# A change to a kernel

A Trainium2 kernel in Tile for eight cores. Each change is traced through the code before it is run; then its result is given, and at the end why.

## The inputs

From the reference program:

~~~python
kernel_name = 'mk_flamingo_gated_d2_seqx_r4_c6ae40'
~~~

The reference program's inputs, by name, type and shape, before any split over the cores:

~~~text
x: bfloat16 [16, 128, 512]
ctx_512: bfloat16 [16, 128, 128]
g_xattn: bfloat16 [2]
g_ffn: bfloat16 [2]
L0_xattn_Wq: bfloat16 [2048, 512]
L0_xattn_w_kc_q: bfloat16 [16, 128, 384]
L0_xattn_w_kc_kv: bfloat16 [16, 128, 128]
L0_xattn_W_qr: bfloat16 [16, 384, 64]
L0_xattn_W_kr: bfloat16 [16, 128, 64]
L0_xattn_Wo: bfloat16 [512, 2048]
L0_ffn_Wr: bfloat16 [512, 8]
L0_ffn_br: bfloat16 [8]
L0_ffn_W1: bfloat16 [512, 2048]
L0_ffn_b1: bfloat16 [2048]
L0_ffn_W2: bfloat16 [2048, 512]
L0_ffn_b2: bfloat16 [512]
L0_ffn_A1: bfloat16 [8, 16, 512]
L0_ffn_B1: bfloat16 [8, 2048, 16]
L0_ffn_A2: bfloat16 [8, 16, 2048]
L0_ffn_B2: bfloat16 [8, 512, 16]
L1_xattn_Wq: bfloat16 [512, 512]
L1_xattn_Wkv_expand: bfloat16 [1024, 128]
L1_xattn_Wout: bfloat16 [512, 512]
L1_ffn_U: bfloat16 [8, 512, 64]
L1_ffn_V: bfloat16 [8, 64, 512]
L1_ffn_W1: bfloat16 [512, 512]
L1_ffn_b1: bfloat16 [512]
L1_ffn_W2: bfloat16 [512, 8]
L1_ffn_b2: bfloat16 [8]
~~~

## The kernel

This version passes the check below. Parts that the changes do not touch are left out, as marked.

~~~python
import ml_dtypes
import numpy as np
import concourse.bass as bass
import concourse.tile as tile
from concourse import mybir
BF = mybir.dt.bfloat16
F32 = mybir.dt.float32
F16 = mybir.dt.float16
I32 = mybir.dt.int32
U32 = mybir.dt.uint32
ALU = mybir.AluOpType
ACT = mybir.ActivationFunctionType
AX = mybir.AxisListType
ALL8 = ("core_a", "core_b", "hbm")
QUAD = ("core_a", "core_b")
GROUPS = [list(range(8))]
def input_shard_spec():
    return {
        "x": (ALL8, None, None),
        "ctx_512": (ALL8, None, None),
        "L0_xattn_Wq": (ALL8, None),
        "L0_xattn_w_kc_q": (ALL8, None, None),
# ... lines 23 to 35 left out
def _const_full():
    ident = np.eye(128, dtype=np.float32)
    sel = np.zeros((128, 4, 128), np.float32)
    for p in range(128):
        if p % 32 < 4:
            sel[p, p % 32, :] = 1.0
    neg = np.where(np.arange(128)[:, None] >= np.arange(128)[None, :], 0.0, -1e30)
    iota = np.tile(np.arange(8, dtype=np.float32), (128, 2))
    return np.concatenate(
        [ident, sel.reshape(128, 512), neg, neg.T, iota], axis=1
    ).astype(ml_dtypes.bfloat16)
def _rope():
    inv = 1.0 / 10000.0 ** (np.arange(0, 128, 2, dtype=np.float32) / 128)
    fr = np.arange(128, dtype=np.float32)[:, None] * inv[None, :]
    sin = np.repeat(np.sin(fr), 2, axis=-1)
    cos = np.repeat(np.cos(fr), 2, axis=-1)
    sin = np.concatenate([-sin[:, :64], sin[:, 64:]], axis=1)
    return np.concatenate([cos, sin], axis=1).astype(np.float32)
class Op:
    def __init__(self, eng, calls, reads, writes, dur, table=None):
        self.eng, self.calls, self.reads, self.writes = eng, calls, reads, writes
        self.dur, self.table = dur, table
        self.deps, self.users, self.slots = {}, [], []
def _region(ap):
    pairs = ap.ap
    ps = pairs[0][0]
    lo = ap.offset % ps if ps else 0
    hi = lo + sum(st * (n - 1) for st, n in pairs[1:]) + 1
    plo = ap.offset // ps if ps else 0
    return ap.tensor.name, lo, hi, plo, plo + pairs[0][1]
def _free(ap):
    n = 1
    for _, k in ap.ap[1:]:
        n *= k
    return n
def _overlap(a, b):
    return a[1] < b[2] and b[1] < a[2] and a[3] < b[4] and b[3] < a[4]
class Recorder:
    def __init__(self):
        self.on, self.ops, self.slot_of, self.caps, self.avail = False, [], {}, {}, {}
    def engine(self, real, name):
        rec = self
        class Proxy:
            def __getattr__(self, method):
                fn = getattr(real, method)
                def call(*args, **kwargs):
                    if rec.on:
                        return rec.add(name, method, fn, args, kwargs)
                    return fn(*args, **kwargs)
                return call
        return Proxy()
    def tile(self, t, key, cap):
        self.slot_of[t[:].tensor.name] = key
        self.caps[key] = cap
        return t
    def add(self, eng, method, fn, args, kwargs):
        aps = [a for a in args if isinstance(a, bass.AP)]
        writes = [_region(aps[0])]
        reads = [_region(a) for a in aps[1:]]
# ... lines 95 to 104 left out
        if eng == "PE":
            n = _free(aps[2]) if method == "matmul" else 128
            dur = max(25.0, n / 1.95 + 2.5)
            k = aps[1].ap[0][1]
            if method == "matmul" and k in (32, 64):
                dur *= 0.55
        elif eng == "ACT":
            dur = 52 + 0.833 * n
            func = args[2] if method == "activation" else None
            table = {ACT.Exp: "exp", ACT.Gelu_apprx_tanh: "gelu", ACT.Tanh: "gelu"}.get(func)
        elif eng == "POOL":
            dur = 505.0 if method == "tensor_tensor" else 100.0
        elif method == "reciprocal":
            dur = 50 + 8.0 * n
        elif method in ("tensor_copy", "tensor_scalar"):
            dur = 65 + (1.04 if wide and psum else 0.52 if wide or psum else 0.26) * n
            if len(aps) > 2:
                dur += 60
        else:
            dur = 65 + (1.04 if wide or psum else 0.52) * n
        last = self.ops[-1] if self.ops else None
        if eng == "PE" and last is not None and last.eng == "PE" and last.writes[0][0] == writes[0][0] and last.dur < 520 and not self.fence:
            last.calls.append((fn, args, kwargs))
            last.reads += reads
            last.writes += writes
            last.dur += dur
            return
        self.fence = False
        self.ops.append(Op(eng, [(fn, args, kwargs)], reads, writes, dur, table))
    def special(self, fn, reads, writes, dur, delay):
        op = Op("POOL", [(fn, (), {})], [_region(a) for a in reads], [_region(a) for a in writes], dur)
        op.delay = delay
        self.ops.append(op)
    def graph(self):
        writers, readers, chain = {}, {}, {}
        first, group = {}, {}
        for i, op in enumerate(self.ops):
            op.idx = i
            lat = {}
            def dep(j, extra):
                if j != i:
                    lat[j] = max(lat.get(j, 0), extra)
            for r in op.reads:
                for j, w in writers.get(r[0], ()):
                    if _overlap(r, w):
                        dep(j, 1)
            for w in op.writes:
                for j, v in writers.get(w[0], ()):
                    if _overlap(w, v):
                        dep(j, 1)
                for j, v in readers.get(w[0], ()):
                    if _overlap(w, v):
                        dep(j, 1)
                if op.eng == "PE":
                    if w[0] in chain:
                        dep(chain[w[0]], 0)
                    chain[w[0]] = i
            for r in op.reads:
                readers.setdefault(r[0], []).append((i, r))
            for w in op.writes:
                writers.setdefault(w[0], []).append((i, w))
            op.deps = lat
            for j in lat:
                self.ops[j].users.append(i)
            for t in {w[0] for w in op.writes}:
                if t in self.slot_of and t not in first:
                    first[t] = i
        for t, i in first.items():
            if self.slot_of[t] not in ("P:sc", "P:pt"):
                continue
            mine = [j for j in range(i + 1, len(self.ops)) if self.ops[j].eng == "PE" and self.ops[j].writes[0][0] == t]
            inner = {j for j, op in enumerate(self.ops) if any(r[0] == t for r in op.reads + op.writes)}
            if t in self.early:
                mine = mine[:1]
            for j in mine:
                for k, e in list(self.ops[j].deps.items()):
                    if k not in inner and k < i and k not in self.ops[i].deps:
                        self.ops[i].deps[k] = e
                        self.ops[k].users.append(i)
        self.first = first
        self.last = {}
        for i, op in enumerate(self.ops):
            for reg in op.reads + op.writes:
                if reg[0] in self.slot_of:
                    self.last.setdefault(reg[0], set()).add(i)
    def latency(self, a, b):
        if a.eng == b.eng:
            return 0.0 if a.eng == "PE" else 127.0
        return 190.0
    def order(self, pairs, jitter=None):
        ops = self.ops
        rank = [0.0] * len(ops)
        for i in range(len(ops) - 1, -1, -1):
            op = ops[i]
            best = 0.0
            for j in op.users:
                best = max(best, rank[j] + self.latency(op, ops[j]))
            rank[i] = best + op.dur + getattr(op, "delay", 0.0)
            if jitter:
                rank[i] *= jitter[i]
        need = [[] for _ in ops]
        for t, i in self.first.items():
            need[i].append(t)
        pend = {t: len(v) for t, v in self.last.items()}
        uses = [[] for _ in ops]
        for t, v in self.last.items():
            for i in v:
                uses[i].append(t)
        free = {k: [0.0] * c for k, c in self.caps.items()}
        for t in self.last:
            if t not in self.first:
                free[self.slot_of[t]].pop()
        eng = {}
        table = None
        end, start = {}, {}
        left = {i: len(op.deps) for i, op in enumerate(ops)}
        ready = {i for i, n in left.items() if n == 0}
        rel = {t: 0.0 for t in pend}
        reserved = {}
        def est(i):
            op = ops[i]
            t = eng.get(op.eng, 0.0)
            for j in op.deps:
                t = max(t, end[j] + getattr(ops[j], "delay", 0.0) + (self.latency(ops[j], op) if op.deps[j] else 0.0))
            for r in op.reads:
                t = max(t, self.avail.get(r[0], 0.0))
            for name in need[i]:
                key = self.slot_of[name]
                mate = pairs.get(name)
                if name in reserved:
                    t = max(t, reserved[name])
                    continue
                k = 2 if mate else 1
                f = sorted(free[key])
                if len(f) < k:
                    return None
                t = max(t, f[k - 1] + 190.0)
            return t
        while ready:
            cand = [(est(i), i) for i in ready]
            cand = [(t, i) for t, i in cand if t is not None]
            assert cand, [(i, ops[i].eng, ops[i].writes[0], need[i]) for i in ready]
            t0, i0 = min(cand)
            e0 = ops[i0].eng
            slack = 60.0 if e0 != "PE" else 30.0
            best = max((rank[i], i) for t, i in cand if ops[i].eng == e0 and t <= t0 + slack)[1]
            op = ops[best]
            t = est(best)
# ... lines 253 to 268 left out
            eng[op.eng] = end[best]
            for name in uses[best]:
                rel[name] = max(rel[name], end[best])
                pend[name] -= 1
                if pend[name] == 0:
                    free[self.slot_of[name]].append(rel[name])
            ready.discard(best)
            for j in op.users:
                left[j] -= 1
                if left[j] == 0:
                    ready.add(j)
        assert len(start) == len(ops)
        self.start, self.end = start, end
        return sorted(start, key=lambda i: (start[i], i)), max(end.values())
    def issue(self, order):
        self.on = False
        for i in order:
            for fn, args, kwargs in self.ops[i].calls:
                fn(*args, **kwargs)
def kernel(tc, ins, outs):
    nc = tc.nc
    out = outs[0]
    SP = nc.sync
    rec = Recorder()
    PE, DVE = rec.engine(nc.tensor, "PE"), rec.engine(nc.vector, "DVE")
    ACTE, POOL = rec.engine(nc.scalar, "ACT"), rec.engine(nc.gpsimd, "POOL")
    pools = [
        tc.sbuf_pool(name="w", bufs=1),
        tc.sbuf_pool(name="a", bufs=2),
        tc.sbuf_pool(name="s", bufs=4),
# ... lines 299 to 303 left out
    class Slots:
        def __init__(self, pool, bufs):
            self.pool, self.bufs = pool, bufs
        def tile(self, shape, dt, name, tag=None):
            return rec.tile(self.pool.tile(shape, dt, name=name, tag=tag or name), "S:" + (tag or name), self.bufs)
    ap_, sp = Slots(ap0, 2), Slots(sp0, 4)
    def mm(o, l, r, start, stop):
        PE.matmul(o, l, r, start=start, stop=stop, skip_group_check=True)
    def W(shape, name, dt=BF):
        return wp.tile(shape, dt, name=name)
    xp = [rec.tile(pac.tile([128, 512], F32, name=f"xp{b}"), f"P:xp{b}", 1) for b in range(2)]
    def SC():
        return rec.tile(psc.tile([128, 8, 128], F32, name="sc"), "P:sc", 2)
    def PT(dt=F32):
        return rec.tile(pst.tile([128, 512 if dt is F32 else 1024], dt, name="pt"), "P:pt", 2)
    def copy(eng, o, i):
        if eng is ACTE:
            ACTE.copy(o, i)
        else:
            eng.tensor_copy(o, i)
    cst = W([128, 912], "cst")
    crow = W([1, 128], "crow")
    rope = W([128, 256], "rope", F32)
    cst_d = nc.inline_tensor(_const_full(), name="cst_d")
    rope_d = nc.inline_tensor(_rope(), name="rope_d")
    ident = cst[:, 0:128]
    sel = cst[:, 128:640].rearrange("p (i c) -> p i c", i=4)
    neg = cst[:, 640:768]
    negT = cst[:, 768:896]
    iota8 = cst[:, 896:912].rearrange("p (k e) -> p k e", k=2)
    wkcq = W([128, 2, 384], "wkcq")
    wqr = W([128, 2, 3, 64], "wqr")
    wq = W([128, 2, 512], "wq")
    x_sb = W([128, 2, 512], "x_sb")
    ctx = W([128, 2, 128], "ctx")
    wkr = W([128, 16, 64], "wkr")
    wo = W([128, 4, 256], "wo")
    wkckv = W([128, 2, 128], "wkckv")
    g_sb = W([128, 4], "g_sb")
    tanh_g = W([128, 4], "tanh_g", F32)
    SP.dma_start(wkcq[:], ins["L0_xattn_w_kc_q"][:, :, :].rearrange("h k q -> k h q"))
    ACTE.dma_start(cst[:, 0:128], cst_d[:, 0:128])
    ACTE.dma_start(wqr[:], ins["L0_xattn_W_qr"][:, :, :].rearrange("h (t p) r -> p h t r", p=128))
    SP.dma_start(wq[:], ins["L0_xattn_Wq"][:, :].rearrange("(h k) d -> k h d", h=2))
    ACTE.dma_start(wo[:], ins["L0_xattn_Wo"][:, :].rearrange("(t p) k -> p t k", p=128))
    SP.dma_start(wkckv[:], ins["L0_xattn_w_kc_kv"][:, :, :].rearrange("h k c -> k h c"))
    SP.dma_start(g_sb[:, 0:2], ins["g_xattn"][:].partition_broadcast(128))
    SP.dma_start(g_sb[:, 2:4], ins["g_ffn"][:].partition_broadcast(128))
    SP.dma_start(x_sb[:], ins["x"][:, :, :].rearrange("b t d -> t b d"))
    SP.dma_start(ctx[:], ins["ctx_512"][:, :, :].rearrange("b t d -> t b d"))
    SP.dma_start(rope[:], rope_d[:])
    SP.dma_start(wkr[:], ins["L0_xattn_W_kr"][:, :, :].rearrange("h d r -> d h r"))
    SP.dma_start(cst[:, 128:912], cst_d[:, 128:912])
    POOL.memset(crow[:], 1.0)
    ident16 = W([128, 128], "ident16", F16)
    DVE.tensor_copy(ident16[:], ident)
    mhalf = W([128, 1], "mhalf", F32)
    DVE.memset(mhalf[:], -0.5)
    a1s = W([128, 128], "a1s")
    b1s = W([128, 2, 8, 16], "b1s")
    a2s = W([128, 256], "a2s")
    b2s = W([64, 8, 16], "b2s")
    SP.dma_start(a1s[:], ins["L0_ffn_A1"][:, :, :].rearrange("e r d -> (e r) d"))
    for j in range(2):
        SP.dma_start(
            b1s[:, j],
            ins["L0_ffn_B1"][:, j * 128 : j * 128 + 128, :].rearrange("e p r -> p e r"),
        )
    SP.dma_start(a2s[:], ins["L0_ffn_A2"][:, :, :].rearrange("e r f -> (e r) f"))
    SP.dma_start(b2s[:], ins["L0_ffn_B2"][:, :, :].rearrange("e d r -> d e r"))
    wr = W([128, 4, 8], "wr")
    SP.dma_start(wr[:], ins["L0_ffn_Wr"][:, :].rearrange("(t p) e -> p t e", p=128))
    brow = W([1, 16], "brow")
    SP.dma_start(brow[:, 0:8], ins["L0_ffn_br"][:].unsqueeze(0))
    SP.dma_start(brow[:, 8:16], ins["L1_ffn_b2"][:].unsqueeze(0))
    wq1s = W([128, 2, 128], "wq1s")
    wkvs = W([128, 128], "wkvs")
    wouts = W([128, 2, 128], "wouts")
    vs = W([128, 2, 128], "vs")
    us = W([128, 2, 2, 64], "us")
# ... lines 384 to 389 left out
    w1 = W([128, 4, 2048], "w1")
    w2 = W([128, 16, 512], "w2")
    for t in range(4):
        SP.dma_start(w1[:, t], ins["L0_ffn_W1"][t * 128 : t * 128 + 128, :])
    b1pad = W([128, 128], "b1pad")
    b1pad1 = W([32, 128], "b1pad1")
    POOL.memset(b1pad[:], 0.0)
    POOL.memset(b1pad1[:], 0.0)
    b1v = ins["L0_ffn_b1"][:].rearrange("(g i p) -> g i p", g=4, i=4)
    for g in range(4):
        SP.dma_start(b1pad[32 * g : 32 * g + 4, :], b1v[g])
    SP.dma_start(b1pad1[0:4, :], ins["L1_ffn_b1"][:].rearrange("(i p) -> i p", i=4))
    b2bc = W([128, 512], "b2bc")
    SP.dma_start(b2bc[:], ins["L0_ffn_b2"][:].partition_broadcast(128))
    for t in range(4):
        SP.dma_start(
            w2[:, 4 * t : 4 * t + 4],
            ins["L0_ffn_W2"][t * 512 : t * 512 + 512, :].rearrange("(i p) d -> p i d", p=128),
        )
    w1b = W([128, 4, 512], "w1b")
    w2b = W([128, 4, 8], "w2b")
    SP.dma_start(w1b[:], ins["L1_ffn_W1"][:, :].rearrange("(t p) e -> p t e", p=128))
    SP.dma_start(w2b[:], ins["L1_ffn_W2"][:, :].rearrange("(t p) e -> p t e", p=128))
    g1m, g1 = W([128, 512], "g1m", F16), W([128, 8, 512], "g1", F16)
    g2m, g2 = W([128, 1024], "g2m", F16), W([128, 8, 1024], "g2", F16)
    g3m, g3 = W([128, 704], "g3m"), W([128, 8, 704], "g3")
    g4m, g4 = W([128, 1152], "g4m"), W([128, 8, 1152], "g4")
    y_sb = [W([128, 512], f"y{b}") for b in range(2)]
    y_all = [g2[:, :, b * 512 : b * 512 + 512].bitcast(BF) for b in range(2)]
    ones_col = W([128, 1], "ones_col")
    DVE.memset(ones_col[:], 1.0)
    ones_sq = W([128, 128], "ones_sq")
    POOL.memset(ones_sq[:], 1.0)
    ones_row = crow[:]
    def gather_all(pairs, stream=None):
        with tc.collective(replica_groups=GROUPS, shared_outs=[d for d, _ in pairs], sems=len(pairs), stream=stream) as cc:
            incs = []
            for sem, (dst, src) in zip(cc.sems, pairs):
                incs.append(cc.remote_dma_broadcast_einops(dst, src, remote_sem=sem, repeat="R p f -> S p R f"))
            for sem, inc, (dst, src) in zip(cc.sems, incs, pairs):
                cc.wait_inc(sem, inc, acquire=[dst])
    def l1_weights():
        pt = PT(BF)
        for s, src in enumerate((wq1s, wouts, vs)):
            for j in range(2):
                o = s * 256 + j * 128
                PE.transpose(pt[:, o : o + 128], src[:, j], ident)
        for j in range(2):
            PE.transpose(pt[:, 768 + j * 128 : 896 + j * 128], us[:, j].rearrange("d k r -> d (k r)"), ident)
        copy(DVE, g4m[:, 0:256], pt[:, 0:256])
        DVE.tensor_scalar(g4m[:, 256:512], pt[:, 256:512], tanh_g[:, 1:2], None, ALU.mult)
        copy(ACTE, g4m[:, 512:768], pt[:, 512:768])
        ACTE.activation(g4m[:, 768:1024], pt[:, 768:1024], ACT.Identity, scale=tanh_g[:, 3:4])
        pt = PT(BF)
        PE.transpose(pt[:, 0:128], wkvs[:], ident)
        copy(DVE, g4m[:, 1024:1152], pt[:, 0:128])
        rec.special(lambda: gather_all([(g4[:], g4m[:])], stream="l1"), [g4m[:]], [g4[:]], 500.0, 9500.0)
    def layernorm(xin):
        st = sp.tile([128, 6], F32, name="st")
        mv = sp.tile([128, 2], F32, name="mv")
        rs = sp.tile([128, 1], F32, name="rs")
        DVE.bn_stats(st[:], xin)
        DVE.bn_aggr(mv[:], st[:])
        ve = sp.tile([128, 1], F32, name="ve")
        DVE.tensor_scalar(ve[:], mv[:, 1:2], 1e-5, None, ALU.add)
        POOL.tensor_tensor(rs[:], ve[:], mhalf[:], ALU.pow)
        xn = ap_.tile([128, 512], F16, name="xn")
        DVE.tensor_scalar(xn[:], xin, mv[:, 0:1], rs[:], ALU.subtract, ALU.mult)
        return xn
    def transposed(xn):
        pt = PT(F16)
        for t in range(4):
            PE.transpose(pt[:, t * 128 : t * 128 + 128], xn[:, t * 128 : t * 128 + 128], ident16[:])
        xnT = ap_.tile([128, 4, 128], F16, name="xnT")
        copy(DVE, xnT[:], pt[:, 0:512].rearrange("p (t c) -> p t c", t=4))
        return xnT
    kvr, kT0, ctxT, xnT0 = [], [], [], []
    nms = []
# ... lines 468 to 471 left out
    def rope_kv(b):
        kv = ctx[:, b]
        t1 = ap_.tile([128, 128], F32, name="rp1")
        t2 = ap_.tile([128, 128], F32, name="rp2")
        kr = W([128, 128], f"kvrope{b}", F16)
        DVE.tensor_tensor(t1[:], kv, rope[:, 0:128], ALU.mult)
        DVE.tensor_tensor(t2[:, 0:64], ctx[:, b, 64:128], rope[:, 128:192], ALU.mult)
        DVE.tensor_tensor(t2[:, 64:128], ctx[:, b, 0:64], rope[:, 192:256], ALU.mult)
        DVE.tensor_tensor(kr[:], t1[:], t2[:], ALU.add)
        kvr.append(kr)
    def keys(b):
        pt = PT(F16)
        PE.transpose(pt[:, 0:128], kvr[b][:], ident16[:])
        krT = W([128, 128], f"krT{b}", F16)
        copy(DVE, krT[:], pt[:, 0:128])
        pt = PT(BF)
        PE.transpose(pt[:, 0:128], ctx[:, b], ident)
        cxT = W([128, 128], f"cxT{b}")
        copy(ACTE, cxT[:], pt[:, 0:128])
        ctxT.append(cxT)
        kt = W([128, 8, 128], f"kT0_{b}", F16)
        pk = SC()
        for R in range(8):
            mm(pk[:, R], wkr[:, 2 * R : 2 * R + 2].rearrange("p h r -> p (h r)"), krT[:], start=(R % 4 == 0), stop=True)
        copy(DVE, kt[:, 0:4], pk[:, 0:4])
        copy(ACTE, kt[:, 4:8], pk[:, 4:8])
        kT0.append(kt)
    heads = []
    def softmax_T(b, layer, score_ops, scoreT_ops):
        DT = F16 if layer == 0 else BF
        nm = nms[layer][b]
        for half in range(2):
            yield f"s{half}"
            t = SC()
            score_ops(t, half)
            DVE.tensor_reduce(nm[:, 2 * half : 2 * half + 2, 0:4], t[:].rearrange("p (g i) c -> p g i c", g=2), AX.X, ALU.max, negate=True)
        yield "n"
        pt = PT(DT)
        PE.transpose(pt[:, 0:128], nm[:].rearrange("p g i -> p (g i)"), ident if DT is BF else ident16[:])
        nmT = ap_.tile([128, 128], DT, name="nmT")
        copy(DVE, nmT[:], pt[:, 0:128])
        es = []
        for half in range(2):
            yield f"t{half}"
            t = SC()
            scoreT_ops(t, half)
            for i in range(4):
                for r in range(2):
                    g = 2 * half + r
                    mm(t[:, 4 * r + i], sel[32 * g : 32 * g + 32, i], nmT[32 * g : 32 * g + 32, :], start=False, stop=True)
            e = ap_.tile([128, 8, 128], DT, name=f"e{layer}{half}", tag=f"e{half}")
            ACTE.activation(e[:], t[:], ACT.Exp)
            es.append(e)
        return es
    def whole(b):
        xnT = xnT0[b]
        qT = ap_.tile([128, 8, 128], F16, name="qT")
# ... lines 529 to 539 left out
        def sc(t, half):
            for i in range(4):
                for r in range(2):
                    R = half * 4 + i
                    mm(t[:, 4 * r + i], qT[64 * r : 64 * r + 64, R], kt[64 * r : 64 * r + 64, R], start=(i == 0), stop=True)
        def scT(t, half):
            for i in range(4):
                for r in range(2):
                    R = half * 4 + i
                    mm(t[:, 4 * r + i], kt[64 * r : 64 * r + 64, R], qT[64 * r : 64 * r + 64, R], start=(i == 0), stop=False)
        es = yield from softmax_T(b, 0, sc, scT)
        cTs, cns = [], []
        def ctx_mm(half):
            ps = PT()
            pc = SC()
            for j in range(8):
                mm(ps[:, j : j + 1], es[half][:, j], ones_col[:], start=(j == 0), stop=True)
            for j in range(8):
                mm(pc[:, j], es[half][:, j], kvr[b][:], start=(j % 4 == 0), stop=True)
            rec = ap_.tile([128, 8], F32, name="rec0")
            DVE.reciprocal(rec[:], ps[:, 0:8])
            cn = ap_.tile([128, 8, 128], F16, name="cn", tag="c1")
            DVE.tensor_tensor(cn[:], pc[:], rec[:].unsqueeze(2).to_broadcast([128, 8, 128]), ALU.mult)
            cns.append(cn)
        def ctx_tr(half):
            pt = PT(F16)
            for j in range(8):
                PE.transpose(pt[:, j * 128 : j * 128 + 128], cns[half][:, j], ident16[:])
            cT = ap_.tile([128, 8, 128], F16, name="cT", tag="c0")
            copy(ACTE, cT[:], pt[:].rearrange("p (t c) -> p t c", t=8))
            cTs.append(cT)
# ... lines 571 to 578 left out
        for half in range(2):
# ... lines 580 to 597 left out
        lg = sp.tile([128, 8], F32, name="lg")
        copy(DVE, lg[:], pl[:, 0:8])
        m8 = sp.tile([128, 8], F32, name="m8")
        i8 = sp.tile([128, 8], U32, name="i8")
        DVE.max(m8[:], lg[:])
        z = sp.tile([128, 8], F32, name="z")
        DVE.tensor_scalar(z[:], m8[:], m8[:, 0:1], 0.5, ALU.subtract, ALU.mult)
        th = sp.tile([128, 8], F32, name="th")
        ACTE.activation(th[:], z[:], ACT.Tanh)
        DVE.max_index(i8[:], m8[:], lg[:])
        idf = sp.tile([128, 2], F32, name="idf")
        DVE.tensor_copy(idf[:], i8[:, 0:2])
        oh = sp.tile([128, 2, 8], BF, name="oh")
        DVE.tensor_tensor(oh[:], iota8, idf[:].unsqueeze(2).to_broadcast([128, 2, 8]), ALU.is_equal)
        m01 = ap_.tile([128, 2, 128], BF, name="m01")
# ... lines 613 to 616 left out
        den = sp.tile([128, 8], F32, name="den")
        DVE.tensor_scalar(den[:], th[:], -1.0, 1.0, ALU.mult, ALU.add)
        DVE.reciprocal(den[:], den[:])
        ex = sp.tile([128, 8], F32, name="ex")
        sm = sp.tile([128, 1], F32, name="sm")
# ... lines 622 to 624 left out
        w01 = sp.tile([128, 2], F32, name="w01")
        DVE.tensor_scalar(w01[:], ex[:, 0:2], sm[:], tanh_g[:, 2:3], ALU.mult, ALU.mult)
        ohw = sp.tile([128, 2, 8], BF, name="ohw")
        DVE.tensor_tensor(ohw[:], oh[:], w01[:].unsqueeze(2).to_broadcast([128, 2, 8]), ALU.mult)
        dg = ap_.tile([128, 3, 128], BF, name="dg")
# ... lines 630 to 632 left out
        def base(g):
            ph = SC()
            for q in range(2):
                gg = 2 * g + q
                mm(ph[:, 4 * q : 4 * q + 4].rearrange("p i c -> p (i c)"), b1pad[32 * gg : 32 * gg + 32, :], sel[32 * gg : 32 * gg + 32].rearrange("p i c -> p (i c)"), start=True, stop=False)
            for i in range(8):
                ft = 8 * g + i
                for t in range(4):
                    mm(ph[:, i], w1[:, t, ft * 128 : ft * 128 + 128], xnT[:, t], start=False, stop=False)
            return ph
# ... lines 643 to 651 left out
        mT = ap_.tile([128, 2, 128], BF, name="mT")
# ... lines 653 to 655 left out
        wB = ap_.tile([128, 2, 128], BF, name="wB")
        copy(DVE, wB[:], pw[:, 0:256].rearrange("p (k c) -> p k c", k=2))
        aa = {}
        def lora(k, g):
            for i in range(8):
                ft = 8 * g + i
                mm(phs[g][:, i], g3[:, ft // 2, (ft % 2) * 128 : (ft % 2) * 128 + 128], mT[:, k], start=False, stop=True)
            a = ap_.tile([128, 8, 128], BF, name=f"a{k}")
            ACTE.activation(a[:], phs[g][:], ACT.Gelu_apprx_tanh)
            aa[k, g] = a
        def down(k, g):
            p2 = phs[0]
            for i in range(8):
                ft = 8 * g + i
                mm(p2[:, k], aa[k, g][:, i], g3[:, ft // 2, 256 + (ft % 2) * 128 : 384 + (ft % 2) * 128], start=(g == 0 and i == 0 and k == 0), stop=(g == 1 and i == 7))
        def mix(g):
            c0 = ap_.tile([128, 8, 128], BF, name="c0")
            c1 = ap_.tile([128, 8, 128], BF, name="c1")
            DVE.tensor_tensor(c0[:], aa[0, g][:], wB[:, 0:1].to_broadcast([128, 8, 128]), ALU.mult)
            DVE.tensor_tensor(c1[:], aa[1, g][:], wB[:, 1:2].to_broadcast([128, 8, 128]), ALU.mult)
            DVE.tensor_tensor(c0[:], c0[:], c1[:], ALU.add)
            for i in range(8):
                mm(xp[b][:], c0[:, i], w2[:, 8 * g + i], start=False, stop=False)
# ... lines 679 to 694 left out
        ts = ap_.tile([128, 2, 128], BF, name="ts")
# ... lines 696 to 699 left out
        mix(0)
        yield "w1"
        mix(1)
        yield "e"
        pt = PT(BF)
        PE.transpose(pt[:, 0:128], ts[:, 0], ident)
        tsT = ap_.tile([128, 128], BF, name="tsT")
        copy(DVE, tsT[:], pt[:, 0:128])
        mm(xp[b][:], dg[:, 2], b2bc[:], start=False, stop=False)
        mm(xp[b][:], tsT[:], g3[:, :, 640:704], start=False, stop=True)
        yield "L"
        xn = layernorm(xp[b][:])
        yield "TR"
        xnT = transposed(xn)
        yield "Q"
        qT = ap_.tile([128, 4, 128], BF, name="qT1")
        pq = PT()
        for j in range(4):
            for t in range(4):
                mm(pq[:, j * 128 : j * 128 + 128], g4[:, 2 * t + j // 2, (j % 2) * 128 : (j % 2) * 128 + 128], xnT[:, t], start=(j == 0 and t == 0), stop=(t == 3))
        ACTE.activation(qT[:], pq[:].rearrange("p (t c) -> p t c", t=4), ACT.Copy, scale=float(1.0 / np.sqrt(32.0)))
        kt1 = kT1[b]
        def sc1(t, half):
            for r in range(2):
                mm(t[:, 4 * r : 4 * r + 4].rearrange("p i c -> p (i c)"), ident, neg.unsqueeze(1).to_broadcast([128, 4, 128]), start=True, stop=False)
            for j in range(4):
                for r in range(2):
                    g = 2 * half + r
                    mm(t[:, 4 * r + j], qT[32 * g : 32 * g + 32, j], kt1[32 * g : 32 * g + 32, j], start=False, stop=True)
        def scT1(t, half):
            for r in range(2):
                mm(t[:, 4 * r : 4 * r + 4].rearrange("p i c -> p (i c)"), ident, negT.unsqueeze(1).to_broadcast([128, 4, 128]), start=True, stop=False)
            for j in range(4):
                for r in range(2):
                    g = 2 * half + r
                    mm(t[:, 4 * r + j], kt1[32 * g : 32 * g + 32, j], qT[32 * g : 32 * g + 32, j], start=False, stop=False)
        es1 = yield from softmax_T(b, 1, sc1, scT1)
        o_sb = ap_.tile([128, 4, 4, 32], BF, name="o_sb")
        rec = ap_.tile([128, 16], F32, name="rec")
        def values(half):
            pv = PT()
            pvv = pv[:, 0:264].rearrange("p (h d) -> p h d", h=8)
            for n in range(8):
                r, j = n // 4, n % 4
                mm(pvv[:, n], es1[half][:, n], v1[b][:, 4 * j + 2 * half + r], start=(n == 0), stop=True)
            DVE.reciprocal(rec[:, half * 8 : half * 8 + 8], pvv[:, :, 32])
            DVE.tensor_tensor(
                o_sb[:, :, 2 * half : 2 * half + 2].rearrange("p j r d -> p r j d"),
                pvv[:, :, 0:32].rearrange("p (r j) d -> p r j d", r=2),
                rec[:, half * 8 : half * 8 + 8].rearrange("p (r j) -> p r j", r=2).unsqueeze(3).to_broadcast([128, 2, 4, 32]),
                ALU.mult,
            )
        yield "P0"
        values(0)
        yield "P1"
        values(1)
        yield "X"
        pt = PT(BF)
        for j in range(4):
            PE.transpose(pt[:, j * 128 : j * 128 + 128], o_sb[:, j].rearrange("p h d -> p (h d)"), ident)
        oT = ap_.tile([128, 4, 128], BF, name="oT")
        copy(ACTE, oT[:], pt[:, 0:512].rearrange("p (t c) -> p t c", t=4))
        yield "O"
        for j in range(4):
            mm(xp[b][:], oT[:, j], g4[:, 2 * j : 2 * j + 2, 256:512], start=False, stop=(j == 3))
        yield "FL"
        xn = layernorm(xp[b][:])
        yield "FT"
        xnT = transposed(xn)
        yield "H"
        ph = SC()
        mm(ph[:, 0:4].rearrange("p i c -> p (i c)"), b1pad1[:], sel[0:32].rearrange("p i c -> p (i c)"), start=True, stop=False)
        for i in range(4):
            for t in range(4):
                mm(ph[:, i], w1b[:, t, i * 128 : i * 128 + 128], xnT[:, t], start=False, stop=(t == 3))
        hT = ap_.tile([128, 4, 128], BF, name="hT")
# ... lines 776 to 778 left out
        for t in range(4):
            mm(pv1, xnT[:, t], g4[:, 2 * t : 2 * t + 2, 512:768], start=(t == 0), stop=(t == 3))
        yield "B"
        pl = PT()
        mm(pl[:, 0:8], ones_row, brow[:, 8:16], start=True, stop=False)
        for i in range(4):
            mm(pl[:, 0:8], hT[:, i], w2b[:, i], start=False, stop=(i == 3))
        nmx = sp.tile([128, 1], F32, name="nmx")
        DVE.tensor_reduce(nmx[:], pl[:, 0:8], AX.X, ALU.max, negate=True)
        al = sp.tile([128, 8], F32, name="al")
        sm = sp.tile([128, 1], F32, name="sm1")
        ACTE.activation(al[:], pl[:, 0:8], ACT.Exp, bias=nmx[:], accum_out=sm[:])
        DVE.reciprocal(sm[:], sm[:])
        va = ap_.tile([128, 8, 64], BF, name="va")
        DVE.scalar_tensor_tensor(va[:], pv1.rearrange("p (k r) -> p k r", k=8), sm[:], al[:].unsqueeze(2).to_broadcast([128, 8, 64]), ALU.mult, ALU.mult)
        yield "A"
        pt = PT(BF)
        for p in range(4):
            PE.transpose(pt[:, p * 128 : p * 128 + 128], va[:, 2 * p : 2 * p + 2].rearrange("p k r -> p (k r)"), ident)
        vx = ap_.tile([128, 4, 128], BF, name="vx")
        copy(DVE, vx[:], pt[:, 0:512].rearrange("p (t c) -> p t c", t=4))
        yield "U"
        for p in range(4):
            mm(xp[b][:], vx[:, p], g4[:, 2 * p : 2 * p + 2, 768:1024], start=False, stop=(p == 3))
        copy(DVE, y_sb[b][:, 0:256], xp[b][:, 0:256])
        copy(ACTE, y_sb[b][:, 256:512], xp[b][:, 256:512])
    kT1, v1 = [], []
    def l1_kv(b):
        cT = ctxT[b][:]
        kt = W([128, 4, 128], f"kT1_{b}")
        pk = PT()
        for j in range(4):
            mm(pk[:, j * 128 : j * 128 + 128], g4[:, j, 1024:1152], cT, start=(j == 0), stop=True)
        copy(ACTE, kt[:], pk[:].rearrange("p (t c) -> p t c", t=4))
        kT1.append(kt)
        v = W([128, 16, 33], f"v1_{b}")
        POOL.memset(v[:, :, 32:33], 1.0)
        pv = PT()
        mm(pv[:], cT, g4[:, 4:8, 1024:1152], start=True, stop=True)
        copy(ACTE, v[:, :, 0:32], pv[:].rearrange("p (h d) -> p h d", h=16))
        v1.append(v)
    manual = tc.manual_schedule(engines={mybir.EngineType.PE, mybir.EngineType.DVE, mybir.EngineType.Activation})
    manual.__enter__()
    wkcqT = W([128, 2, 3, 128], "wkcqT")
    for h in range(2):
        pt = PT(BF)
        for t in range(3):
            PE.transpose(pt[:, t * 128 : t * 128 + 128], wkcq[:, h, t * 128 : t * 128 + 128], ident)
        copy(DVE if h == 0 else ACTE, wkcqT[:, h], pt[:, 0:384].rearrange("p (t k) -> p t k", t=3))
    G = W([128, 2, 64], "G", F16)
    pg = PT()
    for h in range(2):
        for t in range(3):
            mm(pg[:, h * 64 : h * 64 + 64], wkcqT[:, h, t], wqr[:, h, t], start=(t == 0 and h == 0), stop=(t == 2))
    copy(DVE, G[:], pg[:, 0:128].rearrange("p (h r) -> p h r", h=2))
    pm = SC()
    for t in range(4):
        for h in range(2):
            mm(pm[:, t, h * 64 : h * 64 + 64], wq[:, h, t * 128 : t * 128 + 128], G[:, h], start=(t == 0 and h == 0), stop=True)
    copy(DVE, g1m[:, 0:256], pm[:, 0:2].rearrange("p t c -> p (t c)"))
    copy(ACTE, g1m[:, 256:512], pm[:, 2:4].rearrange("p t c -> p (t c)"))
    xn0 = [layernorm(x_sb[:, b]) for b in range(2)]
    ACTE.activation(tanh_g[:], g_sb[:], ACT.Tanh)
    woT = W([128, 2, 512], "woT")
    for h in range(2):
        pt = PT(BF)
        for t in range(4):
            PE.transpose(pt[:, t * 128 : t * 128 + 128], wo[:, t, h * 128 : h * 128 + 128], ident)
        copy(ACTE if h else DVE, woT[:, h], pt[:, 0:512])
    pn = SC()
    for h in range(2):
        pnh = pn[:, 4 * h : 4 * h + 4].rearrange("p t c -> p (t c)")
        mm(pnh, wkckv[:, h], woT[:, h], start=True, stop=True)
        if h:
            DVE.tensor_scalar(g2m[:, 512:1024], pnh, tanh_g[:, 0:1], None, ALU.mult)
        else:
            ACTE.activation(g2m[:, 0:512], pnh, ACT.Identity, scale=tanh_g[:, 0:1])
    for b in range(2):
        xnT0.append(transposed(xn0[b]))
    for b in range(2):
        rope_kv(b)
    pt = PT(BF)
    for j in range(2):
        PE.transpose(pt[:, j * 128 : j * 128 + 128], b1s[:, j].rearrange("p e r -> p (e r)"), ident)
        PE.transpose(pt[:, 256 + j * 128 : 384 + j * 128], a2s[:, j * 128 : j * 128 + 128], ident)
    PE.transpose(pt[:, 512:640], a1s[:], ident)
    PE.transpose(pt[:, 640:704], b2s[:].rearrange("d e r -> d (e r)"), ident[0:64, 0:64])
    copy(ACTE, g3m[:], pt[:, 0:704])
    for b in range(2):
        keys(b)
    gather_all([(g1[:], g1m[:]), (g2[:], g2m[:]), (g3[:], g3m[:])])
    rec.on, rec.fence = True, True
    rec.avail = {g2[:].tensor.name: 4000.0, g3[:].tensor.name: 9000.0, w1[:].tensor.name: 12000.0, w2[:].tensor.name: 18000.0}
    gens = [whole(0), whole(1)]
    def upto(g, label):
        for lab in g:
            rec.fence = True
            if lab == label:
                return
    upto(gens[0], "tr")
    l1_weights()
    upto(gens[0], "w0")
    for b in range(2):
        l1_kv(b)
    upto(gens[0], None)
    upto(gens[1], None)
    pairs = {h[0][:].tensor.name: h[1][:].tensor.name for h in heads}
    rec.early = set(pairs) | set(pairs.values())
    rec.graph()
    order, _ = rec.order(pairs)
    rec.issue(order)
    manual.__exit__(None, None, None)
    gather_all([(y_all[b], y_sb[b][:]) for b in range(2)])
    for b in range(2):
        SP.dma_start(out[:, :, :].rearrange("(r b) t d -> b t r d", b=2)[b], y_all[b])
    for p in reversed(pools):
        p.__exit__(None, None, None)
~~~

## The check

Each version is built for the chip and then run in the instruction-level simulator with its race detector on. The run must end, and the outputs must be finite and agree with the reference within bounds. A version can fail by a data race, a semaphore race, a deadlock, NaN or inf, wrong values, a read of memory that it has not written, or a refusal by the build. The simulator fills memory that was never written with NaN and refuses most reads of bytes that still belong to an earlier tile. Tile gives a tile its slot at its first write; tiles of one tag take their slots in the order in which the code first writes them, while other ready work may be reordered; a deadlock over slots is found when the kernel is built. The race detector takes semaphore waits and drains, with what follows from them, as order. Queue order serves between TensorE's matmuls and transposes, except in the row-tile case below; on another engine it does not order a compute instruction's write after an earlier compute instruction's read, whatever the distance. It also counts as data races, when nothing orders them, two engines on one PSUM bank and 32-partition quadrant, reads included; two matmuls from different row tiles of one tiling mode into one bank and quadrant; and two Pool instructions in which different Q7 cores both read or both write the same 16 partitions, the cores being counted from each operand's start partition. A wait on an engine's compute instruction covers its earlier compute instructions. Most reads of SBUF or PSUM bytes last written under another tensor's name are refused, padding included.

## Change 1, to the kernel above

~~~diff
--- before.py
+++ after.py
@@ -39,10 +39,14 @@
     for p in range(128):
         if p % 32 < 4:
             sel[p, p % 32, :] = 1.0
-    neg = np.where(np.arange(128)[:, None] >= np.arange(128)[None, :], 0.0, -1e30)
+    u, v = np.arange(128)[:, None] % 64, np.arange(64)[None, :]
+    neg, negT = np.where(v > u, -1e30, 0.0), np.where(u > v, -1e30, 0.0)
+    neg[127], negT[0] = -1e30, -1e30
+    pick, pickT = ident.copy(), ident.copy()
+    pick[127], pickT[0] = np.arange(128) < 64, np.arange(128) >= 64
     iota = np.tile(np.arange(8, dtype=np.float32), (128, 2))
     return np.concatenate(
-        [ident, sel.reshape(128, 512), neg, neg.T, iota], axis=1
+        [ident, sel.reshape(128, 512), neg, negT, iota, pick, pickT], axis=1
     ).astype(ml_dtypes.bfloat16)
 def _rope():
     inv = 1.0 / 10000.0 ** (np.arange(0, 128, 2, dtype=np.float32) / 128)
@@ -55,7 +59,7 @@
     def __init__(self, eng, calls, reads, writes, dur, table=None):
         self.eng, self.calls, self.reads, self.writes = eng, calls, reads, writes
         self.dur, self.table = dur, table
-        self.deps, self.users, self.slots = {}, [], []
+        self.deps, self.users, self.delays = {}, [], {}
 def _region(ap):
     pairs = ap.ap
     ps = pairs[0][0]
@@ -128,12 +132,15 @@
             last.reads += reads
             last.writes += writes
             last.dur += dur
+            last.mms.append((n, aps[1].ap[0][1] if method == "matmul" else 128))
             return
         self.fence = False
         self.ops.append(Op(eng, [(fn, args, kwargs)], reads, writes, dur, table))
-    def special(self, fn, reads, writes, dur, delay):
-        op = Op("POOL", [(fn, (), {})], [_region(a) for a in reads], [_region(a) for a in writes], dur)
-        op.delay = delay
+        if eng == "PE":
+            self.ops[-1].mms = [(n, aps[1].ap[0][1] if method == "matmul" else 128)]
+    def special(self, fn, reads, writes, delays):
+        op = Op("POOL", [(fn, (), {})], [_region(a) for a in reads], [_region(a) for a in writes], 300.0)
+        op.delays = {_region(a)[0]: d for a, d in zip(writes, delays)}
         self.ops.append(op)
     def graph(self):
         writers, readers, chain = {}, {}, {}
@@ -198,8 +205,8 @@
             op = ops[i]
             best = 0.0
             for j in op.users:
-                best = max(best, rank[j] + self.latency(op, ops[j]))
-            rank[i] = best + op.dur + getattr(op, "delay", 0.0)
+                best = max(best, rank[j] + self.latency(op, ops[j]) + (max([op.delays.get(r[0], 0.0) for r in ops[j].reads]) if op.delays else 0.0))
+            rank[i] = best + op.dur
             if jitter:
                 rank[i] *= jitter[i]
         need = [[] for _ in ops]
@@ -225,7 +232,7 @@
             op = ops[i]
             t = eng.get(op.eng, 0.0)
             for j in op.deps:
-                t = max(t, end[j] + getattr(ops[j], "delay", 0.0) + (self.latency(ops[j], op) if op.deps[j] else 0.0))
+                t = max(t, end[j] + max([ops[j].delays.get(r[0], 0.0) for r in op.reads] if ops[j].delays else [0.0]) + (self.latency(ops[j], op) if op.deps[j] else 0.0))
             for r in op.reads:
                 t = max(t, self.avail.get(r[0], 0.0))
             for name in need[i]:
@@ -289,7 +296,7 @@
     nc = tc.nc
     out = outs[0]
     SP = nc.sync
-    rec = Recorder()
+    rec = recorder = Recorder()
     PE, DVE = rec.engine(nc.tensor, "PE"), rec.engine(nc.vector, "DVE")
     ACTE, POOL = rec.engine(nc.scalar, "ACT"), rec.engine(nc.gpsimd, "POOL")
     pools = [
@@ -321,16 +328,18 @@
             ACTE.copy(o, i)
         else:
             eng.tensor_copy(o, i)
-    cst = W([128, 912], "cst")
+    cst = W([128, 1040], "cst")
     crow = W([1, 128], "crow")
     rope = W([128, 256], "rope", F32)
     cst_d = nc.inline_tensor(_const_full(), name="cst_d")
     rope_d = nc.inline_tensor(_rope(), name="rope_d")
     ident = cst[:, 0:128]
     sel = cst[:, 128:640].rearrange("p (i c) -> p i c", i=4)
-    neg = cst[:, 640:768]
-    negT = cst[:, 768:896]
-    iota8 = cst[:, 896:912].rearrange("p (k e) -> p k e", k=2)
+    neg = cst[:, 640:704]
+    negT = cst[:, 704:768]
+    pick = cst[:, 784:912]
+    pickT = cst[:, 912:1040]
+    iota8 = cst[:, 768:784].rearrange("p (k e) -> p k e", k=2)
     wkcq = W([128, 2, 384], "wkcq")
     wqr = W([128, 2, 3, 64], "wqr")
     wq = W([128, 2, 512], "wq")
@@ -353,7 +362,7 @@
     SP.dma_start(ctx[:], ins["ctx_512"][:, :, :].rearrange("b t d -> t b d"))
     SP.dma_start(rope[:], rope_d[:])
     SP.dma_start(wkr[:], ins["L0_xattn_W_kr"][:, :, :].rearrange("h d r -> d h r"))
-    SP.dma_start(cst[:, 128:912], cst_d[:, 128:912])
+    SP.dma_start(cst[:, 128:1040], cst_d[:, 128:1040])
     POOL.memset(crow[:], 1.0)
     ident16 = W([128, 128], "ident16", F16)
     DVE.tensor_copy(ident16[:], ident)
@@ -430,6 +439,13 @@
                 cc.wait_inc(sem, inc, acquire=[dst])
     def l1_weights():
         pt = PT(BF)
+        for j in range(2):
+            PE.transpose(pt[:, j * 128 : j * 128 + 128], b1s[:, j].rearrange("p e r -> p (e r)"), ident)
+            PE.transpose(pt[:, 256 + j * 128 : 384 + j * 128], a2s[:, j * 128 : j * 128 + 128], ident)
+        PE.transpose(pt[:, 512:640], a1s[:], ident)
+        PE.transpose(pt[:, 640:704], b2s[:].rearrange("d e r -> d (e r)"), ident[0:64, 0:64])
+        copy(ACTE, g3m[:], pt[:, 0:704])
+        pt = PT(BF)
         for s, src in enumerate((wq1s, wouts, vs)):
             for j in range(2):
                 o = s * 256 + j * 128
@@ -443,7 +459,7 @@
         pt = PT(BF)
         PE.transpose(pt[:, 0:128], wkvs[:], ident)
         copy(DVE, g4m[:, 1024:1152], pt[:, 0:128])
-        rec.special(lambda: gather_all([(g4[:], g4m[:])], stream="l1"), [g4m[:]], [g4[:]], 500.0, 9500.0)
+        rec.special(lambda: gather_all([(g3[:], g3m[:]), (g4[:], g4m[:])], stream="l1"), [g3m[:], g4m[:]], [g3[:], g4[:]], [9000.0, 16000.0])
     def layernorm(xin):
         st = sp.tile([128, 6], F32, name="st")
         mv = sp.tile([128, 2], F32, name="mv")
@@ -719,34 +735,37 @@
                 mm(pq[:, j * 128 : j * 128 + 128], g4[:, 2 * t + j // 2, (j % 2) * 128 : (j % 2) * 128 + 128], xnT[:, t], start=(j == 0 and t == 0), stop=(t == 3))
         ACTE.activation(qT[:], pq[:].rearrange("p (t c) -> p t c", t=4), ACT.Copy, scale=float(1.0 / np.sqrt(32.0)))
         kt1 = kT1[b]
+        def masked(t, rows, cols):
+            for c in range(2):
+                for r in range(2):
+                    h = 64 * (c ^ r)
+                    mm(t[:, 4 * r : 4 * r + 4, h : h + 64], rows[h : h + 64], cols[h : h + 64].unsqueeze(1).to_broadcast([64, 4, 64]), start=(c == 0), stop=False)
         def sc1(t, half):
-            for r in range(2):
-                mm(t[:, 4 * r : 4 * r + 4].rearrange("p i c -> p (i c)"), ident, neg.unsqueeze(1).to_broadcast([128, 4, 128]), start=True, stop=False)
+            masked(t, pick, neg)
             for j in range(4):
                 for r in range(2):
                     g = 2 * half + r
                     mm(t[:, 4 * r + j], qT[32 * g : 32 * g + 32, j], kt1[32 * g : 32 * g + 32, j], start=False, stop=True)
         def scT1(t, half):
-            for r in range(2):
-                mm(t[:, 4 * r : 4 * r + 4].rearrange("p i c -> p (i c)"), ident, negT.unsqueeze(1).to_broadcast([128, 4, 128]), start=True, stop=False)
+            masked(t, pickT, negT)
             for j in range(4):
                 for r in range(2):
                     g = 2 * half + r
                     mm(t[:, 4 * r + j], kt1[32 * g : 32 * g + 32, j], qT[32 * g : 32 * g + 32, j], start=False, stop=False)
         es1 = yield from softmax_T(b, 1, sc1, scT1)
         o_sb = ap_.tile([128, 4, 4, 32], BF, name="o_sb")
-        rec = ap_.tile([128, 16], F32, name="rec")
+        rcp = ap_.tile([128, 16], F32, name="rcp")
         def values(half):
             pv = PT()
             pvv = pv[:, 0:264].rearrange("p (h d) -> p h d", h=8)
             for n in range(8):
                 r, j = n // 4, n % 4
                 mm(pvv[:, n], es1[half][:, n], v1[b][:, 4 * j + 2 * half + r], start=(n == 0), stop=True)
-            DVE.reciprocal(rec[:, half * 8 : half * 8 + 8], pvv[:, :, 32])
+            DVE.reciprocal(rcp[:, half * 8 : half * 8 + 8], pvv[:, :, 32])
             DVE.tensor_tensor(
                 o_sb[:, :, 2 * half : 2 * half + 2].rearrange("p j r d -> p r j d"),
                 pvv[:, :, 0:32].rearrange("p (r j) d -> p r j d", r=2),
-                rec[:, half * 8 : half * 8 + 8].rearrange("p (r j) -> p r j", r=2).unsqueeze(3).to_broadcast([128, 2, 4, 32]),
+                rcp[:, half * 8 : half * 8 + 8].rearrange("p (r j) -> p r j", r=2).unsqueeze(3).to_broadcast([128, 2, 4, 32]),
                 ALU.mult,
             )
         yield "P0"
@@ -798,10 +817,15 @@
         vx = ap_.tile([128, 4, 128], BF, name="vx")
         copy(DVE, vx[:], pt[:, 0:512].rearrange("p (t c) -> p t c", t=4))
         yield "U"
-        for p in range(4):
-            mm(xp[b][:], vx[:, p], g4[:, 2 * p : 2 * p + 2, 768:1024], start=False, stop=(p == 3))
-        copy(DVE, y_sb[b][:, 0:256], xp[b][:, 0:256])
-        copy(ACTE, y_sb[b][:, 256:512], xp[b][:, 256:512])
+        for c in range(2):
+            rec.fence = True
+            for p in range(4):
+                mm(xp[b][:, c * 256 : c * 256 + 256], vx[:, p], g4[:, 2 * p + c, 768:1024], start=False, stop=(p == 3))
+            copy((DVE, ACTE)[c], y_sb[b][:, c * 256 : c * 256 + 256], xp[b][:, c * 256 : c * 256 + 256])
+    def store(b, c):
+        part = y_all[b][:, :, c * 256 : c * 256 + 256]
+        gather_all([(part, y_sb[b][:, c * 256 : c * 256 + 256])], stream=f"y{b}{c}")
+        SP.dma_start(out[:, :, c * 256 : c * 256 + 256].rearrange("(r b) t d -> b t r d", b=2)[b], part)
     kT1, v1 = [], []
     def l1_kv(b):
         cT = ctxT[b][:]
@@ -819,6 +843,12 @@
         v1.append(v)
     manual = tc.manual_schedule(engines={mybir.EngineType.PE, mybir.EngineType.DVE, mybir.EngineType.Activation})
     manual.__enter__()
+    rec.on, rec.fence = True, True
+    ready = [(wkcq, 2600), (wqr, 4000), (wq, 3500), (g_sb, 4300), (x_sb, 5500), (ctx, 5900), (rope, 6300), (wo, 5500), (wkckv, 6000), (wkr, 8200)]
+    late = [(cst, 2700), (a1s, 11000), (b1s, 11000), (a2s, 11000), (b2s, 11000), (wr, 11000), (brow, 11000), (wq1s, 19000), (wkvs, 19000), (wouts, 19000), (vs, 19000), (us, 20000)]
+    bulk = [(w1, 33000), (b1pad, 33000), (b1pad1, 33000), (b2bc, 33000), (w2, 44000), (w1b, 45000), (w2b, 45000)]
+    rec.avail = {(t if isinstance(t, bass.AP) else t[:]).tensor.name: float(v) for t, v in ready + late + bulk}
+    rec.fence = True
     wkcqT = W([128, 2, 3, 128], "wkcqT")
     for h in range(2):
         pt = PT(BF)
@@ -857,39 +887,32 @@
         xnT0.append(transposed(xn0[b]))
     for b in range(2):
         rope_kv(b)
-    pt = PT(BF)
-    for j in range(2):
-        PE.transpose(pt[:, j * 128 : j * 128 + 128], b1s[:, j].rearrange("p e r -> p (e r)"), ident)
-        PE.transpose(pt[:, 256 + j * 128 : 384 + j * 128], a2s[:, j * 128 : j * 128 + 128], ident)
-    PE.transpose(pt[:, 512:640], a1s[:], ident)
-    PE.transpose(pt[:, 640:704], b2s[:].rearrange("d e r -> d (e r)"), ident[0:64, 0:64])
-    copy(ACTE, g3m[:], pt[:, 0:704])
     for b in range(2):
+        rec.fence = True
         keys(b)
-    gather_all([(g1[:], g1m[:]), (g2[:], g2m[:]), (g3[:], g3m[:])])
-    rec.on, rec.fence = True, True
-    rec.avail = {g2[:].tensor.name: 4000.0, g3[:].tensor.name: 9000.0, w1[:].tensor.name: 12000.0, w2[:].tensor.name: 18000.0}
+    rec.special(lambda: gather_all([(g1[:], g1m[:]), (g2[:], g2m[:])]), [g1m[:], g2m[:]], [g1[:], g2[:]], [4000.0, 9000.0])
     gens = [whole(0), whole(1)]
     def upto(g, label):
         for lab in g:
             rec.fence = True
             if lab == label:
                 return
-    upto(gens[0], "tr")
+    rec.fence = True
+    upto(gens[0], "l")
     l1_weights()
     upto(gens[0], "w0")
     for b in range(2):
         l1_kv(b)
     upto(gens[0], None)
     upto(gens[1], None)
+    for b in range(2):
+        for c in range(2):
+            rec.special(lambda b=b, c=c: store(b, c), [y_sb[b][:, c * 256 : c * 256 + 256]], [y_all[b][:, :, c * 256 : c * 256 + 256]], [0.0])
     pairs = {h[0][:].tensor.name: h[1][:].tensor.name for h in heads}
     rec.early = set(pairs) | set(pairs.values())
     rec.graph()
     order, _ = rec.order(pairs)
     rec.issue(order)
     manual.__exit__(None, None, None)
-    gather_all([(y_all[b], y_sb[b][:]) for b in range(2)])
-    for b in range(2):
-        SP.dma_start(out[:, :, :].rearrange("(r b) t d -> b t r d", b=2)[b], y_all[b])
     for p in reversed(pools):
         p.__exit__(None, None, None)
~~~

### Trace

1. The hunks in order.
 - `_const_full`: `neg`, `negT` become 128x64; `pick`, `pickT` are added; the row grows from 912 to 1040 columns.
 - `Op`: `slots` is replaced by `delays`. `add`: `mms` bookkeeping. `special`: a list of delays, duration 300.
 - `order`: rank and `est` use `delays` by tensor name.
 - `kernel`: alias `recorder`; `cst` [128, 1040], new column offsets, and its second DMA covers 128:1040.
 - `l1_weights`: the g3m transposes move in; one collective now sends g3 and g4.
 - `whole`: `masked` replaces the two K=128 mask matmuls per tile; local `rec` becomes `rcp`; the end of "U" is split by column half.
 - `store`: four collectives plus output DMAs, streams `y00` to `y11`.
 - Preamble: recording starts before `wkcqT`; `rec.avail` is filled; g3m work is removed; the g1/g2 gather becomes a special; the final gathers become specials.

2. Do the constants agree in size and place? 128 + 512 + 64 + 64 + 16 + 128 + 128 = 1040. `neg` 640:704, `negT` 704:768, `iota8` 768:784, `pick` 784:912, `pickT` 912:1040 follow the concatenation order. The DMAs 0:128 and 128:1040 write all columns under the name `cst`. Growth is 256 bytes per partition. Nothing is unwritten.

3. Does the mask carry the right values? Columns 0:64 use h=0: `pick[0:64]` is identity, so row q<64 gets `neg[q]`, -1e30 where v>q, and rows q≥64 get 0. Columns 64:128 use h=64: row 127 of `pick` is 1 for q<64 and `neg[127]` is all -1e30, so those rows are masked; q=64..126 get `neg[q]` with u=q-64; q=127 gets 0 because `pick[127,127]` was overwritten by 0. That is causal. Transposed: `pickT[0]` is 1 for rows k≥64 and `negT[0]` is -1e30, masking k≥64 against q<64; k=0 gets 0, as needed. At h=64, rows k<64 get 0 and rows k≥64 are masked where u>v. The numbers match the old `neg` and `neg.T`.

4. Do the accumulate flags suit the split? `t` is [128, 8, 128] F32, 4096 bytes, two banks: indices 0..3 in the first, 4..7 in the second. At c=0 each bank gets `start=True`, clearing its bits and writing one 64-column half of four blocks. At c=1 `start=False` finds clear bits in the other half and overwrites. If the matmuls run in issue order, every column is set before the scores add to it.

5. Which row tiles do the matmuls of `masked` use? `h = 64 * (c ^ r)`, and both operands are `rows[h : h + 64]` and `cols[h : h + 64]`, K=64. The four trips:
 - c=0, r=0: h=0, row tile 0, bank of t[:, 0:4], columns 0:64.
 - c=0, r=1: h=64, row tile 64, bank of t[:, 4:8], columns 64:128.
 - c=1, r=0: h=64, row tile 64, bank of t[:, 0:4], columns 64:128.
 - c=1, r=1: h=0, row tile 0, bank of t[:, 4:8], columns 0:64.
 The output has M=128, so all four quadrants are written each time. The first bank therefore takes trip 1 from row tile 0 and trip 3 from row tile 64, in the same 64-row mode. The second bank takes trips 2 and 4 likewise.

6. Does anything order trip 1 before trip 3? Trip 2 stands between them, but it is in row tile 64, so it orders trip 3 and not trip 1. All four are calls of one recorded PE op (`last.calls.append`), and even separate PE ops would get no semaphore. The Trainium skill's PSUM page says that different row tiles may not access one bank at the same time, that software must synchronise them, and that such writes raise the collision error or give wrong sums. Disjoint columns do not help, since the conflict is by bank and quadrant. Tile gives two TensorE instructions queue order only, which does not serve across row tiles. The suspicion stands.

7. Did the replaced lines have this pattern? The old mask was `ident` with K=128, using all rows. The neighbours keep one row tile per bank: in `sc`, r picks both the 64-row tile and the bank; in the `sel` loop and in `sc1`, g = 2*half + r fixes one 32-row tile per bank; `base` likewise with gg. `masked` is the printed place that crosses them. It runs for both halves, in `sc1` and `scT1`, for both batches, on each core.

8. Does the recorder change break the build? `rec.fence` in "U" needs the closure name, and the local `rec` of `whole` is now `rcp`; the one in `ctx_mm` is local to that function. `mms` exists on each PE op created by `add`. In `est`, readers of g1..g4 have nonempty `reads`, and so have the `store` specials. Parts of `order` and `add` are left out; no printed line shows a refusal.

9. Is g3 written before it is read? `l1_weights` is recorded after label "l", whose yield lies in left-out lines, and before "w0"; the printed reads of g3 are in `lora`, `down` and the end of "e". `graph` orders them by the special's write. The g3m source tiles b1s, a2s, a1s, b2s come from the same DMAs as before.

10. Can `store` overwrite g2 too soon? `y_all` is a bitcast of g2, so its regions overlap the gathered g2 and `graph` adds write-after-read edges from the layer 0 reads. The collective names the part in `shared_outs`, and the output DMA follows on that part with Tile's waits. Column halves of y_sb are each written by one copy before their special. The split "U" has K=128 matmuls, each on half of xp, `rec.fence` separates the two, and the copies read after them. Closed by those dependencies.

11. Weighing: the values, constants and gather order hold on the printed lines. The certain fault is trip 1 against trip 3 (and 2 against 4) of `masked`: two row tiles of the 64-row mode write one PSUM bank and quadrant with no semaphore between. It holds on every schedule, since the four calls sit in one op. The forecast is that the race detector reports a data race at the layer 1 mask matmuls.

Verdict before the run: it fails with a data race (chance of passing: 8 in 100).

### Result

The version failed with a data race.

~~~text
concourse.bass_interp.WorkerRaceCondition: Worker process crashed during simulation: 1 (exit code 1), 2 (exit code 1), 3 (exit code 1), 4 (exit code 1), 5 (exit code 1), 6 (exit code 1), 7 (exit code 1), 8 (exit code 1)
Worker 1 raised bass_rust.PsumBankConflict: PSUM bank conflict (core 0): PE WRITE(sc_343) and the earlier PE WRITE(sc_343) both use PSUM bank 0, partitions 0-31, and nothing orders them: the earlier instruction is PE instruction #1468 and engine PE is only synchronized with PE instructions through #1426. PSUM collision: two Tensor Engine matmuls from different row tiles (stationary operands at SBUF partitions 0 and 64, tiling mode 64x128) write the same PSUM bank quadrant (partitions 0-127 and 0-127) without ordering. The PE array runs different row tiles of one tiling mode concurrently; on tr [cut]
Prior Instruction I-1391 :  PE Matmult out=[dt.float32@sc_343_set:[[1024, 128], [128, 4], [1, 64]]] in=[dt.bfloat16@cst_114_set+640:[[1040, 64], [0, 4], [1, 64]], dt.bfloat16@cst_114_set+784:[[1040, 64], [1, 128]]] start_tensor_calc=True stop_tensor_calc=False tile_size=(64, 128) tile_position=(0, 0) ldweights=False  layer=timed_kernel
Current Instruction I-1393 :  PE Matmult out=[dt.float32@sc_343_set+64:[[1024, 128], [128, 4], [1, 64]]] in=[dt.bfloat16@cst_114_set+67200:[[1040, 64], [0, 4], [1, 64]], dt.bfloat16@cst_114_set+67344:[[1040, 64], [1, 128]]] start_tensor_calc=False stop_tensor_calc=False tile_size=(64, 128) tile_position=(64, 0) ldweights=False  layer=timed_kernel
Prior Instruction Traceback:
File "kernel.py", line 915, in kernel
rec.issue(order)
File "kernel.py", line 294, in issue
fn(*args, **kwargs)
~~~

## Trying a fix

Steps 5 and 6 found this fault: I-1391 is trip 1 of `masked`, tile_position (0, 0), I-1393 is trip 3, (64, 0), both on `sc_343`, bank 0. Each bank needs one row tile for both halves, so both 64-row blocks of the constants must serve either half.

~~~diff
--- before.py
+++ after.py
@@ -42,7 +42,7 @@
     u, v = np.arange(128)[:, None] % 64, np.arange(64)[None, :]
     neg, negT = np.where(v > u, -1e30, 0.0), np.where(u > v, -1e30, 0.0)
-    neg[127], negT[0] = -1e30, -1e30
-    pick, pickT = ident.copy(), ident.copy()
-    pick[127], pickT[0] = np.arange(128) < 64, np.arange(128) >= 64
+    neg[63::64], negT[::64] = -1e30, -1e30
+    w = np.arange(-64, 128)[None, :]
+    pick, pickT = np.where(u < 63, w == u, w < 0), np.where(u > 0, w == u, w >= 64)
     iota = np.tile(np.arange(8, dtype=np.float32), (128, 2))
     return np.concatenate(
@@ -329,5 +329,5 @@
         else:
             eng.tensor_copy(o, i)
-    cst = W([128, 1040], "cst")
+    cst = W([128, 1168], "cst")
     crow = W([1, 128], "crow")
     rope = W([128, 256], "rope", F32)
@@ -338,6 +338,6 @@
     neg = cst[:, 640:704]
     negT = cst[:, 704:768]
-    pick = cst[:, 784:912]
-    pickT = cst[:, 912:1040]
+    pick = cst[:, 784:976]
+    pickT = cst[:, 976:1168]
     iota8 = cst[:, 768:784].rearrange("p (k e) -> p k e", k=2)
     wkcq = W([128, 2, 384], "wkcq")
@@ -363,5 +363,5 @@
     SP.dma_start(rope[:], rope_d[:])
     SP.dma_start(wkr[:], ins["L0_xattn_W_kr"][:, :, :].rearrange("h d r -> d h r"))
-    SP.dma_start(cst[:, 128:1040], cst_d[:, 128:1040])
+    SP.dma_start(cst[:, 128:1168], cst_d[:, 128:1168])
     POOL.memset(crow[:], 1.0)
     ident16 = W([128, 128], "ident16", F16)
@@ -740,5 +740,5 @@
                 for r in range(2):
                     h = 64 * (c ^ r)
-                    mm(t[:, 4 * r : 4 * r + 4, h : h + 64], rows[h : h + 64], cols[h : h + 64].unsqueeze(1).to_broadcast([64, 4, 64]), start=(c == 0), stop=False)
+                    mm(t[:, 4 * r : 4 * r + 4, h : h + 64], rows[64 * r : 64 * r + 64, 64 - h : 192 - h], cols[64 * r : 64 * r + 64].unsqueeze(1).to_broadcast([64, 4, 64]), start=(c == 0), stop=False)
         def sc1(t, half):
             masked(t, pick, neg)
~~~

Bank r now takes both halves from row tile 64r, where queue order serves; in layer 0 `scT` and the `sel` loop already mix 64-row and 32-row tiles so. Window 64:192 gives columns 0:64, window 0:128 columns 64:128, and the shared -1e30 row meets zeros where it must not act. The row is 128+512+128+16+384 = 1168 columns, 256 bytes more. The main risk is a second fault in the later, unreached `store` collectives or the split "U". Chance of passing: 72 in 100.

The patched version passed the check.

The pass confirms that the conflict in `masked` is gone and that the new windows of `pick` and `pickT` keep the outputs within bounds; the split "U" and `store` ran too, though no run tested them alone, and the patched version was not run on a chip. The patch cures the fault and adds no wait: the 64-row pieces still alternate between two row tiles. It gives up 128 more columns of `cst`. No other printed place crosses row tile and bank.

## Why change 1 failed

Queue order does not serve between TensorE writes to one PSUM bank and quadrant that come from different row tiles of one tiling mode. The rule is on the Trainium skill's PSUM page, which leaves the ordering across row tiles to software. Before the change the K=128 mask matmuls used every row.

The hazard is real on the chip too: that page measured such TensorE writes raising error 1004 at four or more fp32 columns per matmul. This kernel on a chip: not run.

The trace in hindsight. The forecast was right. Steps 5 and 6 decided it, and they hold, as do the counts of steps 2 and 4.

Step 3's mask values were never compared with the reference in the failing run, which stopped at the conflict. The patched version builds `pick`, `pickT` and the mask rows anew, so its pass bears out the causal mask but not those first constants.

Steps 9 and 10, on the g3 and `store` order, were not settled by the failing run either. The patched version leaves those lines alone and passed. Steps 8 and 9 leaned partly on left-out lines, and said so.

To carry over. Where matmuls use fewer than all 128 rows, tabulate row tile against PSUM bank for every trip: two row tiles of one tiling mode that write one bank and quadrant need a wait or an explicit drain between them, even at disjoint columns, or the bank must be kept to one row tile, as the patch does.
